# Masked softmax attention followed by a linear attention stage for batched sequences

A Trainium2 kernel in raw Bass, and a series of changes to it. Each change is traced through the code, then its result is given.

The kernel runs an attention phase and then a projection phase, each as one stream per engine, with raw semaphores ordering the engines. In the attention phase each row has four head groups, and each group's step has 16 turns in which the tensor engine issues score products for the next group's maxima, exponent scores that lag by `LAG` turns, and quarters of later projections. Projections, transposes of the next row and the transposed maxima share two PSUM work banks: `uses_of` sorts them by turn, `use` numbers them, `work_full` counts fills, and `take_bank` waits on `work_read` for the use two places earlier. The scalar engine takes exponentials and high parts, the vector engine takes maxima and low parts, the Pool engine adds probabilities, and the sync engine moves staged rows into `q_stack` and `k_stack`. Row loops are unrolled at both ends, with a hardware loop between.

## The inputs

The reference program's inputs, by name, type and shape:

~~~text
x: float32 [16, 512, 512]
cond_2048: float32 [16, 1024]
mask_BxS_ff1: float32 [16, 512]
mask_BxSx1_fk1: float32 [16, 512, 1]
L0_cond_norm_w: float32 [512]
L0_cond_norm_b: float32 [512]
L0_cond_q_w: float32 [512, 512]
L0_cond_q_b: float32 [512]
L0_cond_k_w: float32 [512, 512]
L0_cond_k_b: float32 [512]
L0_cond_v_w: float32 [512, 512]
L0_cond_v_b: float32 [512]
L0_cond_emb_w: float32 [1024, 1024]
L0_cond_emb_b: float32 [1024]
L0_cond_sb_norm_w: float32 [512]
L0_cond_sb_norm_b: float32 [512]
L0_cond_out_w: float32 [512, 512]
L0_cond_out_b: float32 [512]
L1_cond_ln_w: float32 [512]
L1_cond_ln_b: float32 [512]
L1_cond_Wq: float32 [512, 512]
L1_cond_bq: float32 [512]
L1_cond_Wk: float32 [512, 512]
L1_cond_bk: float32 [512]
L1_cond_Wv: float32 [512, 512]
L1_cond_bv: float32 [512]
L1_cond_W_emb: float32 [1024, 1024]
L1_cond_b_emb: float32 [1024]
L1_cond_ln2_w: float32 [512]
L1_cond_ln2_b: float32 [512]
L1_cond_W_out: float32 [512, 512]
L1_cond_b_out: float32 [512]
~~~

## The kernel

This version passes the check below. Parts that the changes do not touch are left out, as marked.

~~~python
from contextlib import ExitStack
import concourse.bass as bass
from concourse import mybir
F32 = mybir.dt.float32
F32R = mybir.dt.float32r
ALU = mybir.AluOpType
ACT = mybir.ActivationFunctionType
AXX = mybir.AxisListType.X
P = 128
T = 512
D = 512
TT = T // P
KT = D // P
DH0 = 32
HG = P // DH0
NG = KT
SLOTS = TT * HG
LAG = 3
H0 = NG * HG
DH1 = 64
H1 = D // DH1
TE = 1024
CT = TE // P
EPS = 1e-5
BIG = 1000000.0
DMA = 16
ROWS_MAX = 98
ROWS_EXP = 100
B_ROWS = 2 * (TE // P + 2 * KT) + 3 * KT
def by_head(features):
    return features.rearrange("p (j m) -> p m j", j=HG)
def as_by_head(features):
    return features.rearrange("p (m j) -> p m j", j=HG)
def high_of_weight(act, raw, row_scale, hi, hi_done, src=lambda w: w, dst=lambda w: w):
    for kt in range(KT):
        if row_scale is None:
            act.activation(dst(hi[:, kt, :]), src(raw[:, kt, :]), ACT.Copy).then_inc(hi_done, 1)
        else:
            act.activation(dst(hi[:, kt, :]), src(raw[:, kt, :]), ACT.Copy, scale=row_scale[:, kt:kt + 1]
                           ).then_inc(hi_done, 1)
def low_of_weight(dve, raw, row_scale, hi, lo, hi_done, lo_done, src=lambda w: w, dst=lambda w: w):
    for kt in range(KT):
        dve.wait_ge(hi_done, kt + 1)
        high = dst(hi[:, kt, :].bitcast(F32))
        if row_scale is None:
            last = dve.tensor_tensor(dst(lo[:, kt, :]), src(raw[:, kt, :]), high, ALU.subtract)
        else:
            last = dve.scalar_tensor_tensor(out=dst(lo[:, kt, :]), in0=src(raw[:, kt, :]),
                                            scalar=row_scale[:, kt:kt + 1], in1=high,
                                            op0=ALU.mult, op1=ALU.subtract)
    last.then_inc(lo_done, 1)
class Shared:
    def __init__(self, nc, ctx, B):
        def sb(name, shape):
            return ctx.enter_context(nc.sbuf_tensor(name, shape, F32))
        self.ident = sb("ident", [P, P])
        self.film_a = [sb(f"film_a{i}", [P, KT, B]) for i in range(2)]
        self.film_b = [sb(f"film_b{i}", [P, KT, B]) for i in range(2)]
        self.mask1_col = sb("mask1_col", [P, TT, B])
        self.cols = sb("b_cols", [P, B_ROWS])
        self.eb = [self.cols[:, 16 * i:16 * i + 8] for i in range(2)]
        self.n2w = [self.cols[:, 16 * i + 8:16 * i + 12] for i in range(2)]
        self.n2b = [self.cols[:, 16 * i + 12:16 * i + 16] for i in range(2)]
        self.lnw, self.lnb, self.k_b = (self.cols[:, 32 + 4 * i:36 + 4 * i] for i in range(3))
def attention_phase(nc, shared, x, mask, mask1, norm_w, norm_b, q_w, q_b, k_w, k_b, v_w, v_b, cond, films, b_vectors,
                    yT_dram, sums_dram, mb_dram, mb1_dram):
    B = x.shape[0]
    with ExitStack() as ctx:
        def sb(name, shape, dt=F32):
            return ctx.enter_context(nc.sbuf_tensor(name, shape, dt))
        def bank(name):
            return ctx.enter_context(nc.psum_tensor(name, [P, 512], F32))
        def sem(name):
            return ctx.enter_context(nc.semaphore(name))
# ... lines 75 to 86 left out
        sums_stage = sb("sums_stage", [P, T])
        negmax = sb("negmax", [P, SLOTS])
        shift = sb("shift", [SLOTS, 2, P], F32R)
        ident = shared.ident
        head_sel = sb("head_sel", [P, NG, DH0])
# ... lines 92 to 114 left out
        mb = probs[0:B, 3, 1:3, :]
        nb_rep = probs[:, 3, 3, :].rearrange("p (k c) -> p k c", k=KT)
        stats = sb("stats", [P, TT, 6])
        mv = sb("mv", [P, TT, 2])
        var_eps = sb("var_eps", [P, TT])
        rstd = sb("rstd", [P, TT])
        minus_half = sb("minus_half", [P, TT])
        max_bank = [bank(f"max_bank{i}") for i in range(2)]
        exp_bank = [bank(f"exp_bank{i}") for i in range(2)]
        y_bank = bank("y_bank")
        sums_bank = bank("sums_bank")
        work_bank = [bank(f"work_bank{i}") for i in range(2)]
        ident_zero, ident_done = sem("ident_zero"), sem("ident_done")
        norm_in, bias_in, mask_in = sem("norm_in"), sem("bias_in"), sem("mask_in")
        cond_in, b_rows_in, emb_in = sem("cond_in"), sem("b_rows_in"), sem("emb_in")
        cond_act, cond_turned, condT_done = sem("cond_act"), sem("cond_turned"), sem("condT_done")
        film_full, film_copied, row_sel_done = sem("film_full"), sem("film_copied"), sem("row_sel_done")
        film_made, film_step = sem("film_made"), sem("film_step")
        ones_set, ones_in, head_sel_zero = sem("ones_set"), sem("ones_in"), sem("head_sel_zero")
        w_in = {n: sem(f"w{n}_in") for n in "qkv"}
        cols_made, cols_done = sem("cols_made"), sem("cols_done")
        nb_rep_done = sem("nb_rep_done")
        w_hi_done, w_split = {n: sem(f"w{n}_hi_done") for n in "qkv"}, sem("w_split")
        bias_made, bias_full, v_bias_done = sem("bias_made"), sem("bias_full"), sem("v_bias_done")
        bias_turned, bias_done = sem("bias_turned"), sem("bias_done")
        mb_step, mb_stored = sem("mb_step"), sem("mb_stored")
        x_in, ln_stats = sem("x_in"), sem("ln_stats")
        rstd_done, xhat_done = sem("rstd_done"), sem("xhat_done")
        work_full, work_read = sem("work_full"), sem("work_read")
        hi_done = sem("hi_done")
        stack_in = [sem(f"stack_in{g}") for g in range(NG)]
        shift_hi, shift_in = sem("shift_hi"), [sem(f"shift_in{g}") for g in range(NG)]
        max_full, max_done = sem("max_full"), sem("max_done")
        exp_full, exp_done = sem("exp_full"), sem("exp_done")
        probs_added, pv_done = sem("probs_added"), sem("pv_done")
        v_done, v_added = sem("v_done"), sem("v_added")
        y_read, y_stored = sem("y_read"), [sem(f"y_stored{i}") for i in range(2)]
        sums_full, sums_read, sums_stored = sem("sums_full"), sem("sums_read"), sem("sums_stored")
        def projections(g, last):
            early, late = (8, 9, 10, 11), (13, 14, 15, 15)
            pair = [("q", "q", (g + 2) % NG, (0, 1, 2, 3)), ("k", "k", (g + 2) % NG, (4, 5, 6, 7))]
            if g == 0:
                return pair + [("v2", "v", 2, early), ("v3", "v", 3, late)]
            if g == 1:
                return [("q", "q", 3, (0, 1, 2, 3)), ("k", "k", 3, (4, 5, 6, 7))]
            if last:
                return []
            if g == 2:
                return pair + [("q1", "q", 1, late)]
            return [("k", "k", 1, (0, 1, 2, 3)), ("v0", "v", 0, (5, 7, 8, 9)), ("v1", "v", 1, late)]
        X_TURNS = (9, 11, 13, 14)
        MAX_TURN = 12
        def uses_of(g, last):
            at = [(slots[0], name) for name, _, _, slots in projections(g, last)]
            if g == 1 and not last:
                at += [(k, f"x{tt}") for tt, k in enumerate(X_TURNS)]
            if not last or g < NG - 1:
                at += [(MAX_TURN, "m")]
            return [name for _, name in sorted(at)]
        FIRST_USES = [f"x{tt}" for tt in range(TT)] + ["q0", "k0", "q1", "k1", "m", "v0", "v1"]
        USES = sum(len(uses_of(g, False)) for g in range(NG))
        assert USES % 2 == 0
        def maxima(k):
            return range(min(k * 3 // 2, SLOTS), min((k + 1) * 3 // 2, SLOTS))
        def exp_of(b, g, k):
            if k >= LAG:
                return b, g, k - LAG
            return (b, g - 1, k - LAG + SLOTS) if g else (b - 1, NG - 1, k - LAG + SLOTS)
        def use(b, g, what, last=False):
            n = len(FIRST_USES) + sum(len(uses_of(h, last)) for h in range(g)) + uses_of(g, last).index(what)
            return n, b * USES + n
        def step_of(b, g):
            return b * NG + g
        STACK_DMAS = 2 * 3 + 1
        order = {n: dict(src=by_head, dst=as_by_head) if n in "qk" else {} for n in "qkv"}
        def add_probs(eng, s, mt, first=False):
            eng.wait_ge(exp_done, SLOTS * s + HG * (mt + 1))
            if mt == 1:
                if not first:
                    eng.wait_ge(sums_full, s)
                so_far = probs[:, 0, :, :]
            else:
                eng.wait_ge(probs_added, (TT - 1) * s + mt - 1)
                so_far = probs_sum[:, :, :]
            eng.tensor_tensor(probs_sum[:, :, :], so_far, probs[:, mt, :, :], ALU.add
                               ).then_inc(probs_added, 1)
        block = ctx.enter_context(nc.Block())
        @block.sync
        def _(sp):
            sp.dma_start(x_sb[:, :, :], x[0].rearrange("(t p) d -> p t d", p=P)).then_inc(x_in, DMA)
            for i, src in enumerate((norm_w, norm_b)):
                sp.dma_start(small_rows[KT * i:KT * (i + 1), :], src.rearrange("(t p) -> t p", p=P)
                             ).then_inc(norm_in, DMA)
            def load_weight(n, w):
                sp.dma_start(w_raw[n], w.rearrange("(t p) n -> p t n", p=P)).then_inc(w_in[n], DMA)
            def load_emb(i, part):
                sp.dma_start(emb[i][part], films[i][part * 2 * P:(part + 1) * 2 * P, :]
                             .rearrange("(c p) n -> p c n", p=P)).then_inc(emb_in, DMA)
            load_weight("q", q_w)
            sp.dma_start(mask_full, mask).then_inc(mask_in, DMA)
            sp.dma_start(mb1_full, mask1).then_inc(mask_in, DMA)
            load_weight("k", k_w)
            sp.dma_start(cond_rows, cond).then_inc(cond_in, DMA)
            for dst, src in ((raw_bias[:, 0, :], q_b), (raw_bias[:, 1, :], k_b), (v_bias[:, :], v_b)):
                sp.dma_start(dst, src.partition_broadcast(P)).then_inc(bias_in, DMA)
            load_weight("v", v_w)
            at = 0
            for v in b_vectors:
                n = v.shape[0] // P
                sp.dma_start(b_rows[at:at + n, :], v.rearrange("(t p) -> t p", p=P)).then_inc(b_rows_in, DMA)
                at += n
            sp.wait_ge(mb_step, 6)
            sp.dma_start(mb_dram, mb).then_inc(mb_stored, DMA)
            sp.dma_start(mb1_dram, mb1_full).then_inc(mb_stored, DMA)
            sp.wait_ge(mb_stored, 2 * DMA)
            def mask_rows(b, g):
                sp.dma_start(k_stack[96:98, g, :, :].bitcast(F32),
                             mb_dram[b].unsqueeze(1).broadcast_to([2, HG, T])).then_inc(stack_in[g], DMA)
            def stack(n, g):
                parts = {"q": (0, 1, 0), "k": (0, 0, 1)}[n]
                dst = {"q": q_stack, "k": k_stack}[n]
                for row, part in enumerate(parts):
                    sp.dma_start(dst[DH0 * row:DH0 * row + DH0, g, :, :].bitcast(F32),
                                 stage[n][:, part, :].bitcast(F32)).then_inc(stack_in[g], DMA)
            def shift_rows(b, g, count):
                sp.wait_ge(work_read, count)
                for part in range(2):
                    sp.dma_start(q_stack[ROWS_MAX + part:ROWS_MAX + part + 1, g, :, :].bitcast(F32),
                                 shift[:, part, :].bitcast(F32)).then_inc(shift_in[g], DMA)
            sp.wait_ge(ones_set, 1)
            for rows in (q_stack[96:98, :, :, :], k_stack[98:100, :, :, :]):
                sp.dma_start(rows.bitcast(F32).rearrange("p g j t -> p (g j) t"),
                             ones.unsqueeze(1).broadcast_to([2, NG * HG, T])).then_inc(ones_in, DMA)
            mask_rows(0, 0)
            mask_rows(0, 1)
            sp.wait_ge(work_full, TT)
            load_emb(0, 0)
            for i in range(2):
                sp.wait_ge(w_split, i + 1)
                sp.wait_ge(bias_made, i + 1)
                load_emb(0, 1 + i)
            sp.wait_ge(cols_made, 3)
            load_emb(0, 3)
            for g in range(2):
                for i, n in enumerate("qk"):
                    sp.wait_ge(work_read, TT + 2 * g + i + 1)
                    stack(n, g)
            sp.wait_ge(film_full, 1)
            sp.wait_ge(w_split, 3)
            sp.wait_ge(bias_made, 3)
            for part in range(4):
                load_emb(1, part)
            shift_rows(0, 0, FIRST_USES.index("m") + 1)
            def step(b, g, last=False, first=False):
                def copied(name):
                    sp.wait_ge(work_read, use(b, g, name, last)[1] + 1)
                has_next = not last or g < NG - 2
                s_b, s_g = (b, g + 2) if g + 2 < NG else (b + 1, g + 2 - NG)
                if has_next:
                    if not (first and g + 2 < NG):
                        sp.wait_ge(exp_full, SLOTS * (step_of(b, g) - 1))
                    mask_rows(s_b, s_g)
                if g == 2 and not last:
                    sp.wait_ge(work_full, use(b, 1, f"x{TT - 1}")[1] + 1)
                    if not (type(b) is int and b + 2 >= B):
                        load_x(b + 2)
                if has_next and g < NG - 1:
                    copied("q")
                    stack("q", s_g)
                if not (first and g == 0):
                    store_y(b, g - 1) if g else store_y(b - 1, NG - 1)
                if has_next:
                    copied("k")
                    stack("k", s_g)
                if g == 0 and not first:
                    store_sums(b - 1)
                if not last or g < NG - 1:
                    n_b, n_g = (b, g + 1) if g + 1 < NG else (b + 1, 0)
                    shift_rows(n_b, n_g, use(b, g, "m", last)[1] + 1)
                if g == 2 and not last:
                    sp.wait_ge(exp_full, SLOTS * step_of(b, g))
                    copied("q1")
                    stack("q", 1)
            def load_x(b):
                sp.dma_start(x_sb[:, :, :], x[b].rearrange("(t p) d -> p t d", p=P)).then_inc(x_in, DMA)
            def store_y(b, g):
                sp.wait_ge(y_read, step_of(b, g) + 1)
                sp.dma_start(yT_dram[b].rearrange("(j g l) t -> g j l t", j=HG, g=NG)[g], y_stage[:, g % 2, :]).then_inc(y_stored[g % 2], DMA)
            def store_sums(b):
                sp.wait_ge(sums_read, b + 1)
                for j in range(HG):
                    sp.dma_start(sums_dram[b][NG * j:NG * j + NG, :], sums_stage[DH0 * j:DH0 * j + NG, :]
                                 ).then_inc(sums_stored, DMA)
            sp.wait_ge(film_full, 2)
            load_x(1)
            for g in range(NG):
                step(0, g, first=True)
            with sp.Fori(1, B - 2) as b:
                for g in range(NG):
                    step(b, g)
            for g in range(NG):
                step(B - 2, g)
            for g in range(NG):
                step(B - 1, g, last=True)
            store_y(B - 1, NG - 1)
            store_sums(B - 1)
            for i in range(2):
                sp.wait_ge(y_stored[i], DMA * B * NG // 2)
            sp.wait_ge(sums_stored, DMA * HG * B)
        @block.gpsimd
        def _(pool):
            pool.memset(minus_half[:, :], -0.5).then_inc(ident_zero, 1)
            pool.memset(ident[:, :], 0.0).then_inc(ident_zero, 1)
            pool.wait_ge(ident_zero, 2)
            pool.affine_select(out=ident[:, :], in_=ident[:, :], compare_op=ALU.not_equal, fill=1.0,
                               base=0, pattern=[[-1, P]], channel_multiplier=1).then_inc(ident_done, 1)
            def inverse_deviation(b):
                pool.wait_ge(ln_stats, 3 * (b + 1))
                if not (type(b) is int and b == 0):
                    pool.wait_ge(xhat_done, TT * b)
                pool.tensor_tensor(rstd[:, :], var_eps[:, :], minus_half[:, :], ALU.pow).then_inc(rstd_done, 1)
            def step(b, g, first=False, last=False):
                s = step_of(b, g)
                if last and g == NG - 1:
                    return
                add_probs(pool, s, 1, first)
                add_probs(pool, s, 2)
                if g == 0 and not last:
                    inverse_deviation(b + 1)
                add_probs(pool, s, 3)
            inverse_deviation(0)
            for g in range(NG):
                step(0, g, first=(g == 0))
            with pool.Fori(1, B - 1) as b:
                for g in range(NG):
                    step(b, g)
            for g in range(NG):
                step(B - 1, g, last=True)
        @block.tensor
        def _(pe):
# ... lines 355 to 363 left out
            def take_bank(n):
                static, number = n
                if static >= 2:
                    pe.wait_ge(work_read, number - 1)
                return work_bank[static % 2][:, :]
            def project_quarter(what, g, out, kt, first, stop):
# ... lines 370 to 382 left out
            def max_scores(b, g, m, first=False):
# ... lines 384 to 386 left out
                if not (first and m < 2):
                    pe.wait_ge(max_done, SLOTS * step_of(b, g) + m - 1)
                pe.matmul(max_bank[m % 2][:, :], q_stack[0:ROWS_MAX, g, j, nt * P:(nt + 1) * P],
                          k_stack[0:ROWS_MAX, g, j, :], start=True, stop=True).then_inc(max_full, 1)
            def transpose_max(b, g, number):
                out = take_bank(number)
                pe.wait_ge(max_done, SLOTS * (step_of(b, g) + 1))
                pe.transpose(out[0:SLOTS, 0:P], negmax[:, :], ident[:, :]).then_inc(work_full, 1)
            def exp_scores(b, g, k, first=False):
                mt, j = k // HG, k % HG
                if k == 0:
                    pe.wait_ge(shift_in[g], 2 * DMA * (b + 1))
                if not (first and k < 2):
                    pe.wait_ge(exp_done, SLOTS * step_of(b, g) + k - 1)
                pe.matmul(exp_bank[k % 2][:, :], k_stack[0:ROWS_EXP, g, j, mt * P:(mt + 1) * P],
                          q_stack[0:ROWS_EXP, g, j, :], start=True, stop=True).then_inc(exp_full, 1)
            def weigh_values(b, g, mt):
                s = step_of(b, g)
                pe.wait_ge(exp_done, SLOTS * s + HG * (mt + 1))
                pe.wait_ge(v_done, TT * b + mt + 1)
                if mt == 0 and not (type(s) is int and s == 0):
# ... lines 408 to 413 left out
            def sum_probs(b, g):
                s = step_of(b, g)
                pe.wait_ge(probs_added, (TT - 1) * (s + 1))
                if type(s) is int and s == 0:
                    pe.wait_ge(film_step, 2)
# ... lines 419 to 460 left out
            def project(what, g, number):
                out = take_bank((number, number))
                for kt in range(KT):
                    project_quarter(what, g, out, kt, kt == 0, kt == KT - 1)
            pe.wait_ge(nb_rep_done, 1)
            for i, what in enumerate("qk"):
                bias_product(what, exp_bank[i])
                if i == 0:
                    pe.wait_ge(work_read, TT)
                pe.wait_ge(w_split, i + 1)
                project(what, 0, TT + i)
# ... lines 472 to 482 left out
            pe.wait_ge(cols_done, 3)
            for m in range(SLOTS):
                max_scores(0, 0, m, first=True)
                if m == 2:
# ... lines 487 to 510 left out
            def step(b, g, last=False, first=False):
                banks = {}
                has_next = not last or g < NG - 1
                n_b, n_g = (b, g + 1) if g + 1 < NG else (b + 1, 0)
                for k in range(SLOTS):
                    if not (first and g == 0 and k < LAG):
                        exp_slot(*exp_of(b, g, k), first and g == 0)
                    if first and g == 0 and k == LAG:
                        film_columns(1)
                    if has_next:
                        for m in maxima(k)[:1]:
                            max_scores(n_b, n_g, m)
                        if k == MAX_TURN:
                            transpose_max(n_b, n_g, use(b, g, "m", last))
                    for name, what, tile, slots in projections(g, last):
                        for kt in range(KT):
                            if slots[kt] != k:
                                continue
                            if name == "q" and kt == 0 and g == 2:
                                pe.wait_ge(work_read, use(b, 1, f"x{TT - 1}")[1] + 1)
                            if kt == 0:
                                banks[name] = take_bank(use(b, g, name, last))
                            project_quarter(what, tile, banks[name], kt, kt == 0, kt == KT - 1)
                    if g == 1 and not last and k in X_TURNS:
                        tt = X_TURNS.index(k)
                        pe.wait_ge(xhat_done, TT * (b + 1) + tt + 1)
                        transpose_x(tt, use(b, 1, f"x{tt}"))
                    if has_next:
                        for m in maxima(k)[1:]:
                            max_scores(n_b, n_g, m)
# ... lines 541 to 545 left out
            for g in range(NG):
                step(B - 1, g, last=True)
            for e in range(SLOTS - LAG, SLOTS):
                exp_slot(B - 1, NG - 1, e)
            weigh_values(B - 1, NG - 1, TT - 1)
            sum_probs(B - 1, NG - 1)
        @block.scalar
        def _(act):
# ... lines 554 to 562 left out
            def mask_value(b, mt, number):
                act.wait_ge(work_read, number + 1)
                act.activation(v_sb[:, mt, :], v_sb[:, mt, :], ACT.Copy, scale=mask_scale(b, mt)
                               ).then_inc(v_done, 1)
            def mask_scale(b, mt):
                return mask_col[:, mt, bass.ds(b, 1)]
            def exp(b, g, k, first=False):
                mt, j = k // HG, k % HG
                s = step_of(b, g)
                act.wait_ge(exp_full, SLOTS * s + k + 1)
                if j == 0 and not first:
                    act.wait_ge(pv_done, TT * (s - 1) + mt + 1)
                    act.wait_ge(probs_added, (TT - 1) * (s - 1) + max(mt, 1))
                act.activation(probs[:, mt, j, :], exp_bank[k % 2][:, :], ACT.Exp).then_inc(exp_done, 1)
            def copy_y(b, g):
                s = step_of(b, g)
                act.wait_ge(pv_done, TT * (s + 1))
                if not (type(b) is int and b == 0 and g < 2):
# ... lines 581 to 587 left out
            def high_of_w(n):
                act.wait_ge(w_in[n], DMA)
                high_of_weight(act, w_raw[n], nw, w_hi[n], w_hi_done[n], **order[n])
# ... lines 591 to 621 left out
            def step(b, g, last=False, first=False):
                for k in range(SLOTS):
                    if not (first and g == 0 and k < LAG):
                        exp_slot(*exp_of(b, g, k), first and g == 0)
                    for name, what, tile, slots in projections(g, last):
                        if k == slots[-1] and what in "qk":
# ... lines 628 to 631 left out
                            high_of(what, tile, number, static)
                    if g == 1 and not last and k in X_TURNS:
                        tt = X_TURNS.index(k)
                        static, number = use(b, 1, f"x{tt}")
                        high_of_x(tt, number, static)
                    if k == 12 and (g == 0 or (g == NG - 1 and not last)):
                        mt = 2 if g == 0 else 0
                        mask_value(b if g == 0 else b + 1, mt, use(b, g, f"v{mt}", last)[1])
                if g == 0 or (g == NG - 1 and not last):
                    mt = 3 if g == 0 else 1
                    mask_value(b if g == 0 else b + 1, mt, use(b, g, f"v{mt}", last)[1])
# ... lines 643 to 647 left out
            for g in range(NG):
                step(B - 1, g, last=True)
            for e in range(SLOTS - LAG, SLOTS):
                exp_slot(B - 1, NG - 1, e)
            copy_y(B - 1, NG - 1)
            copy_sums(B - 1)
        @block.vector
        def _(dve):
# ... lines 656 to 672 left out
            def low_of_x(tt, static, hi_count):
                dve.wait_ge(hi_done, hi_count)
                cols = slice(tt * P, (tt + 1) * P)
                dve.tensor_tensor(xT_lo[:, :, cols], work_bank[static % 2][:, :].rearrange("p (k t) -> p k t", k=KT),
                                  xT_hi[:, :, cols].bitcast(F32), ALU.subtract).then_inc(work_read, 1)
            def low_of(what, g, static, hi_count):
                dve.wait_ge(hi_done, hi_count)
                dve.scalar_tensor_tensor(out=stage[what][:, 1, :], in0=work_bank[static % 2][:, :],
                                         scalar=bias[what][:, g:g + 1], in1=stage[what][:, 0, :].bitcast(F32),
                                         op0=ALU.add, op1=ALU.subtract).then_inc(work_read, 1)
            def add_value_bias(b, mt, static, number):
                dve.wait_ge(work_full, number + 1)
                if not (type(b) is int and b == 0):
                    dve.wait_ge(pv_done, TT * (step_of(b, 0) - 1) + mt + 1)
                dve.tensor_tensor(v_sb[:, mt, :], work_bank[static % 2][:, :], v_bias[:, :], ALU.add
                                  ).then_inc(work_read, 1)
            def maximum(b, g, m):
                dve.wait_ge(max_full, SLOTS * step_of(b, g) + m + 1)
                dve.tensor_reduce(negmax[:, m:m + 1], max_bank[m % 2][:, :], AXX, ALU.max, negate=True
                                  ).then_inc(max_done, 1)
            def split_shift(b, g, static, number):
                s = step_of(b, g)
                dve.wait_ge(work_full, number + 1)
                if not (type(s) is int and s == 0):
                    p_b, p_g = (b, g - 1) if g else (b - 1, NG - 1)
                    dve.wait_ge(shift_in[p_g], 2 * DMA * (p_b + 1))
                dve.tensor_copy(shift[:, 0, :], work_bank[static % 2][0:SLOTS, 0:P]).then_inc(shift_hi, 1)
                dve.wait_ge(shift_hi, s + 1)
                dve.tensor_tensor(shift[:, 1, :], work_bank[static % 2][0:SLOTS, 0:P],
                                  shift[:, 0, :].bitcast(F32), ALU.subtract).then_inc(work_read, 1)
            dve.memset(ones, 1.0).then_inc(ones_set, 1)
            dve.memset(head_sel[:, :, :], 0.0).then_inc(head_sel_zero, 1)
# ... lines 705 to 728 left out
            def low_of_w(n):
                low_of_weight(dve, w_raw[n], nw, w_hi[n], w_lo[n], w_hi_done[n], w_split, **order[n])
# ... lines 731 to 759 left out
            def by_row(column):
                return column.unsqueeze(2).broadcast_to([P, KT, B])
# ... lines 762 to 771 left out
            n -= 1
            for m in range(SLOTS):
                maximum(0, 0, m)
                if m == 6:
# ... lines 776 to 798 left out
            HIGHS = 2 * NG + TT
            def high_count(b, g, name):
                of_row = [(h, n) for h in range(NG) for n in uses_of(h, False) if n[0] in "qkx"]
                return TT + 4 + HIGHS * b + of_row.index((g, name)) + 1
            def step(b, g, last=False):
                has_next = not last or g < NG - 1
                n_b, n_g = (b, g + 1) if g + 1 < NG else (b + 1, 0)
                for k in range(SLOTS):
                    if has_next:
                        for m in maxima(k):
                            maximum(n_b, n_g, m)
# ... lines 810 to 812 left out
                    if g == 1 and not last and 3 <= k < 3 + TT:
                        normalise_x(b + 1, [k - 3])
                    if g == 1 and not last and k - 1 in X_TURNS:
                        tt = X_TURNS.index(k - 1)
                        low_of_x(tt, use(b, 1, f"x{tt}")[0], high_count(b, 1, f"x{tt}"))
                    if k == 11 and (g == 0 or (g == NG - 1 and not last)):
                        mt = 2 if g == 0 else 0
                        add_value_bias(b if g == 0 else b + 1, mt, *use(b, g, f"v{mt}", last))
                    if has_next and k == MAX_TURN:
                        split_shift(n_b, n_g, *use(b, g, "m", last))
                    if g == 0 and not last and k == 13:
# ... lines 824 to 826 left out
                if g == 2 and not last:
                    low_of("q", 1, use(b, g, "q1")[0], high_count(b, g, "q1"))
                if g == 0 or (g == NG - 1 and not last):
                    mt = 3 if g == 0 else 1
                    add_value_bias(b if g == 0 else b + 1, mt, *use(b, g, f"v{mt}", last))
# ... lines 832 to 838 left out
            for mt in range(1, TT):
                add_probs(dve, step_of(B - 1, NG - 1), mt)
def projection_phase(nc, shared, x, out0_w, out0_b, q_w, q_b, k_w, v_w, v_b, out1_w, out1_b, yT_dram, sums_dram,
                     mb_dram, out):
    B = x.shape[0]
    SILUS = KT - 1
    with ExitStack() as ctx:
        def sb(name, shape, dt=F32):
            return ctx.enter_context(nc.sbuf_tensor(name, shape, dt))
        def sem(name):
            return ctx.enter_context(nc.semaphore(name))
        WEIGHTS = ("out0", "q", "k", "v", "out1")
# ... lines 851 to 854 left out
        def tiles(area, i):
            return area[:, i, :].rearrange("p (t n) -> p t n", t=TT)
# ... lines 857 to 885 left out
        RING = 6
        work_bank = [ctx.enter_context(nc.psum_tensor(f"b_work{i}", [P, 512], F32)) for i in range(RING)]
        sums_bank = ctx.enter_context(nc.psum_tensor("b_sums_bank", [P, 512], F32))
        att_bank = ctx.enter_context(nc.psum_tensor("b_att_bank", [P, 512], F32))
# ... lines 890 to 908 left out
        def tiles_of(letters):
            return [(c, tile) for c in letters for tile in range(TILES)]
        TILES = 4
        ORDER = tiles_of("KLAVMSH") + [("Q", 0), ("Q", 1)] + tiles_of("C") + [("Q", 2), ("Q", 3)] + tiles_of("XJY")
        FIRST = "ASCX"
        def order_of(kind):
            return [u for u in ORDER if not (kind == "first" and u[0] in "LM" or kind == "last" and u[0] in FIRST)]
        PER_ROW = len(ORDER)
        assert PER_ROW % RING == 0
        def use(kind, b, what, tile):
            if kind == "start":
                n = TILES * FIRST.index(what) + tile
                return n, n
            if kind == "end":
                n = len(order_of("last")) + TILES * "LM".index(what) + tile
            else:
                n = order_of(kind).index((what, tile))
            n += TILES * len(FIRST) - (0 if kind == "first" else TILES * 2)
            return n, PER_ROW * b + n
        def bank(u):
            return work_bank[u[0] % RING][:, :]
        def reads(b, u):
            return (PER_ROW // RING) * b + u[0] // RING
        def wait_read(eng, kind, b, what, tile):
            u = use(kind, b, what, tile)
            eng.wait_ge(bank_read[u[0] % RING], reads(b, u) + 1)
# ... lines 935 to 940 left out
        def film_columns(film, kt, b):
            return film[:, kt, bass.ds(b, 1)]
        block = ctx.enter_context(nc.Block())
        @block.sync
        def _(sp):
            def load_y(b):
                sp.dma_start(yT_sb, yT_dram[b].rearrange("(g p) t -> p g t", p=P)).then_inc(y_in, DMA)
                sp.dma_start(sums_sb[:, :], sums_dram[b]).then_inc(y_in, DMA)
            def load_x(b, tt):
                sp.dma_start(x_sb[:, tt, :], x[b][tt * P:(tt + 1) * P, :]).then_inc(x_in[tt], DMA)
            def load_mask_bias(b):
                sp.dma_start(mask_bias[:, :], mb_dram[b].partition_broadcast(P)).then_inc(mask_bias_in, DMA)
            def load_weight(n, w):
                sp.dma_start(w_raw[n], w.rearrange("(t p) n -> p t n", p=P)).then_inc(w_in[n], DMA)
            load_y(0)
            load_weight("out0", out0_w)
            load_weight("k", k_w)
            for tt in range(TT):
                load_x(0, tt)
            for n, v in (("out0", out0_b), ("q", q_b), ("v", v_b), ("out1", out1_b)):
                sp.dma_start(rows[n][:, :], v.partition_broadcast(P)).then_inc(rows_in, DMA)
            load_mask_bias(0)
            load_weight("v", v_w)
            load_weight("q", q_w)
            load_weight("out1", out1_w)
            sp.wait_ge(work_full, use("start", 0, "A", TT - 1)[1] + 1)
            load_y(1)
            def iteration(kind, b, more=True):
                if kind != "last":
                    for g in range(NG):
                        wait_read(sp, kind, b, "K", g)
                    load_mask_bias(b + 1)
                    if more:
                        sp.wait_ge(work_full, use(kind, b, "A", TT - 1)[1] + 1)
                        load_y(b + 2)
                for tt in range(TT + 1):
                    if kind != "first" and tt < TT:
                        store(kind, b, b - 1, tt)
                    if kind != "last" and tt:
                        sp.wait_ge(hat_done["x1"], TT * b + tt)
                        sp.wait_ge(result_biased, TT * b + tt)
                        load_x(b + 1, tt - 1)
            def store(kind, b, row, tt):
                wait_read(sp, kind, b, "M", tt)
                sp.dma_start(out[row][tt * P:(tt + 1) * P, :], result[:, tt, :]).then_inc(stored[tt], DMA)
            iteration("first", 0)
            with sp.Fori(1, B - 2) as b:
                iteration("mid", b)
            iteration("mid", B - 2, more=False)
            iteration("last", B - 1)
            for tt in range(TT):
                store("end", B - 1, B - 1, tt)
            for tt in range(TT):
                sp.wait_ge(stored[tt], DMA * B)
# ... lines 995 to 1007 left out
            def weights(n):
                return w_hi[n], w_lo[n]
# ... lines 1010 to 1050 left out
            def V(kind, b):
                for tt in range(TT):
                    by_position(kind, b, "V", tt, x1T, weights("v"))
# ... lines 1054 to 1057 left out
            def Q(kind, b, tiles):
                for tt in tiles:
                    by_position(kind, b, "Q", tt, x1T, weights("q"))
# ... lines 1061 to 1144 left out
        def _(act):
            def silus(kind, b, what, film, row, count, tiles=range(KT)):
                for kt in tiles:
                    u = use(kind, b, what, kt)
                    act.wait_ge(work_full, u[1] + 1)
                    if kt == 0 and kind != "start":
                        act.wait_ge(sT_lo_done, count)
                    if kt == KT - 1:
                        act.wait_ge(sT_lo_done, count + 1)
                    act.activation(silu[:, kt % SILUS, :], bank(u), ACT.Silu, scale=film_columns(film_a[film], kt, row),
                                   bias=film_columns(film_b[film], kt, row)).then_inc(bank_read[u[0] % RING], 1)
            def copies(kind, b, what, dst, last_reader):
                for i in range(4):
                    u = use(kind, b, what, i)
                    act.wait_ge(work_full, u[1] + 1)
                    act.activation(dst(i), bank(u), ACT.Copy
                                   ).then_inc(bank_read[u[0] % RING] if last_reader else x1T_hi_done, 1)
            def high_of_w(n):
                act.wait_ge(w_in[n], DMA)
                high_of_weight(act, w_raw[n], None if n in ("out0", "out1") else shared.lnw, w_hi[n], w_hi_done[n])
            high_of_w("out0")
            high_of_w("k")
            silus("start", 0, "S", 0, 0, 0)
            for n in ("v", "q", "out1"):
                high_of_w(n)
            copies("start", 0, "X", lambda i: x1T_hi[:, i, :], False)
            def iteration(kind, b):
                for g in range(NG):
                    if g == NG - 1 and kind != "first":
                        silus(kind, b, "L", 1, b - 1, KT * 2 * b, range(0, 2))
                    act.wait_ge(k_max_done, NG * b + g + 1)
                    act.activation(ekT[:, g, :], ekT[:, g, :], ACT.Exp, bias=kmax[:, g:g + 1],
                                   accum_out=ksum[:, g:g + 1]).then_inc(k_exp_done, 1)
                if kind != "first":
                    silus(kind, b, "L", 1, b - 1, KT * 2 * b, range(2, KT))
                for tt in range(TT):
                    wait_read(act, kind, b, "V", tt)
                    act.activation(v_sb[:, tt, :], v_sb[:, tt, :], ACT.Copy, scale=mask_col[:, tt, bass.ds(b, 1)]
                                   ).then_inc(v_done, 1)
                if kind != "last":
                    silus(kind, b, "S", 0, b + 1, KT * (2 * b + 1))
                copies(kind, b, "H", lambda i: ek[:, i, :], True)
                for tt in range(TT):
                    act.wait_ge(q_shifted, TT * b + tt + 1)
                    act.activation(q_sb[:, tt, :], q_sb[:, tt, :], ACT.Exp).then_inc(q_exp_done, 1)
                if kind != "last":
                    copies(kind, b, "X", lambda i: x1T_hi[:, i, :], False)
                copies(kind, b, "J", lambda i: eqT[:, i, :], True)
            iteration("first", 0)
            with act.Fori(1, B - 1) as b:
                iteration("mid", b)
            iteration("last", B - 1)
            silus("end", B - 1, "L", 1, B - 1, KT * (2 * B - 1))
        @block.gpsimd
        def _(pool):
            def inverse_deviation(n, row):
                pool.wait_ge(ln_step[n], 3 * (row + 1))
                pool.tensor_tensor(rstd[n][:, :], var_eps[n][:, :], minus_half[:, :], ALU.pow).then_inc(rstd_done[n], 1)
# ... lines 1203 to 1254 left out
            def full(u):
                dve.wait_ge(work_full, u[1] + 1)
            def read(u):
                return bank_read[u[0] % RING]
# ... lines 1259 to 1319 left out
            def k_max(kind, b, g):
                wait_read(dve, kind, b, "K", g)
                dve.tensor_reduce(kmax[:, g:g + 1], ekT[:, g, :], AXX, ALU.max, negate=True).then_inc(k_max_done, 1)
# ... lines 1323 to 1338 left out
            def low_of_w(n):
                low_of_weight(dve, w_raw[n], None if n in ("out0", "out1") else shared.lnw, w_hi[n], w_lo[n],
                              w_hi_done[n], w_split)
# ... lines 1342 to 1424 left out
_NAMES = ["x", "cond_2048", "mask_BxS_ff1", "mask_BxSx1_fk1", "L0_cond_norm_w", "L0_cond_norm_b", "L0_cond_q_w",
# ... lines 1426 to 1429 left out
def build(nc, i, out):
    B = i["x"].shape[0]
    yT_dram = nc.dram_tensor("yT_scratch", (B, D, T), F32, kind="Internal").ap()
    sums_dram = nc.dram_tensor("sums_scratch", (B, NG * HG, T), F32, kind="Internal").ap()
    mb0_dram = nc.dram_tensor("mask_bias0_scratch", (B, 2, T), F32, kind="Internal").ap()
    mb1_dram = nc.dram_tensor("mask_bias1_scratch", (B, T), F32, kind="Internal").ap()
# ... lines 1436 to 1448 left out
def kernel(**inputs):
# ... lines 1450 to 1454 left out
    for name in _NAMES:
        a = np.ascontiguousarray(inputs[name])
        arrays[f"in_{name}"] = a
        aps[name] = nc.dram_tensor(f"in_{name}", a.shape, mybir.dt.from_np(a.dtype), kind="ExternalInput").ap()
    out = nc.dram_tensor("out_x", arrays["in_x"].shape, F32, kind="ExternalOutput").ap()
# ... lines 1460 to 1463 left out
~~~

## The check

Each version is built for the chip and then run in the instruction-level simulator with its race detector on. The run must end, and the outputs must be finite and agree with the reference within bounds. A version can fail by a data race (a PSUM bank conflict among them), a semaphore race, a deadlock, NaN or inf, wrong values, a read of memory that it has not written, or a refusal by the build. The simulator fills memory that was never written with NaN and refuses most reads of bytes that still belong to an earlier tile.

## Change 1, to the kernel above

~~~diff
--- before.py
+++ after.py
@@ -156,13 +156,13 @@
             if g == 0:
                 return pair + [("v2", "v", 2, early), ("v3", "v", 3, late)]
             if g == 1:
-                return [("q", "q", 3, (0, 1, 2, 3)), ("k", "k", 3, (4, 5, 6, 7))]
+                return [("q", "q", 3, (0, 1, 2, 3)), ("k", "k", 3, (4, 5, 7, 9))]
             if last:
                 return []
             if g == 2:
                 return pair + [("q1", "q", 1, late)]
             return [("k", "k", 1, (0, 1, 2, 3)), ("v0", "v", 0, (5, 7, 8, 9)), ("v1", "v", 1, late)]
-        X_TURNS = (9, 11, 13, 14)
+        X_TURNS = (10, 11, 13, 14)
         MAX_TURN = 12
         def uses_of(g, last):
             at = [(slots[0], name) for name, _, _, slots in projections(g, last)]
~~~

The change spreads the `k` projection of `g == 1` over turns 4, 5, 7 and 9 and moves `X_TURNS` to (10, 11, 13, 14). Two things are to be checked: whether the last `k` quarter reads `xT_hi` and `xT_lo` before `x0` overwrites them, and whether `low_of_x` and `split_shift` raise `work_read` in the order of `uses_of` around turn 12.

`project_quarter` issues k's last quarter on turn 9, and `transpose_x` for x0 comes on turn 10 of the same tensor queue, where matmuls complete in program order. k is use 17 in bank 1; x0 is use 18 in bank 0, and its `take_bank` asks for 17 reads, through q. The scalar engine calls `high_of` for k on turn 9 and `high_of_x` for x0 on turn 10; `low_of_x` for x0 runs on the vector engine's turn 11. Both x0 calls consume a fill that ends after k's reads of `xT_hi` and `xT_lo`, so the overwrite is behind them.

`uses_of` sorts turns 10, 11, 12, 13, 14 into x0 18, x1 19, m 20, x2 21, x3 22. The vector engine reads x0 on turn 11, x1 on turn 12, then m on turn 12 because `split_shift` stands below `low_of_x`, then x2 on 14 and x3 on 15. That is the numbered order. m waits for 19 reads (through x0), x2 for 20 (x1) and x3 for 21 (m); each is an earlier turn's read, and `maxima` is empty from turn 11 on.

Verdict: it passes the check.

Result: the version passed the check.

## Change 2, to the kernel above

~~~diff
--- before.py
+++ after.py
@@ -162,7 +162,7 @@
             if g == 2:
                 return pair + [("q1", "q", 1, late)]
             return [("k", "k", 1, (0, 1, 2, 3)), ("v0", "v", 0, (5, 7, 8, 9)), ("v1", "v", 1, late)]
-        X_TURNS = (9, 11, 13, 14)
+        X_TURNS = (8, 10, 13, 14)
         MAX_TURN = 12
         def uses_of(g, last):
             at = [(slots[0], name) for name, _, _, slots in projections(g, last)]
@@ -291,10 +291,6 @@
                 if not last or g < NG - 1:
                     n_b, n_g = (b, g + 1) if g + 1 < NG else (b + 1, 0)
                     shift_rows(n_b, n_g, use(b, g, "m", last)[1] + 1)
-                if g == 2 and not last:
-                    sp.wait_ge(exp_full, SLOTS * step_of(b, g))
-                    copied("q1")
-                    stack("q", 1)
             def load_x(b):
                 sp.dma_start(x_sb[:, :, :], x[b].rearrange("(t p) d -> p t d", p=P)).then_inc(x_in, DMA)
             def store_y(b, g):
~~~

The change moves `X_TURNS` to (8, 10, 13, 14) and deletes the block in the sync `step` that waits on `exp_full` and `work_read` and then calls `stack("q", 1)`. Two things are to be checked: whether the transposes and `m` fill and free `work_bank` in the order of `uses_of`, and whether `q_stack` group 1 and `stack_in[1]` still receive every row's transfers.

Group 1 of row 0 now numbers q 16, k 17, x0 18, x1 19, m 20, x2 21, x3 22, on turns 0, 4, 8, 10, 12, 13, 14. The vector engine reads x0 on turn 9, x1 on 11, m on 12, x2 on 14 and x3 on 15. m asks for 19 reads, x2 for 20 and x3 for 21, each met by an earlier turn. The banks keep the order.

`if has_next and g < NG - 1` stacks q for groups 2, 3 and 0 only. At `g == 3` group 1 gets `mask_rows` and `stack("k", s_g)`. Row 0 gave `stack_in[1]` 7 × 16 = 112; row 1 gives 4 × 16, so it stops at 176. `STACK_DMAS` is 7, so row 1 needs 224.

In `step(1, 0)`, turn 0, the tensor engine holds at `max_scores(1, 1, 0)`, ahead of q's projection. The vector engine opens that turn waiting for `max_full` at 16 × 5 + 1 = 81. The sync engine sits in `copied("q")`, wanting `work_read` at 32, which the vector engine raises only later. Its next transfer on `stack_in[1]` is `mask_rows(2, 1)`, three steps on. The circle is closed.

Verdict: it deadlocks.

Result: the version deadlocked.

~~~text
DeadlockException: Deadlock detected!
simulate(): machine quiescent with 7 timeline(s) still parked — deadlock:
  Core 0: DVE waits for PE, PE waits for SP, SP waits for DVE.
  The program has branches, so an instruction said to be still to come may never run.
  Core 0: DVE is stuck at I-4125 (TensorReduce, kernel.py:687): max_full (Sem152) is 80 and must be >= 81. PE I-1484 (Matmult, kernel.py:385) would add 1, but comes 1 instruction after I-7687, where PE is stuck; 111 more instructions would add to it.
  Core 0: PE is stuck at I-7687 (FusedRegOps, just before kernel.py:385): stack_in1 (Sem144) is 176 and must be >= 224. SP I-322 (DMACopy, kernel.py:231) would add 16, but comes 58 instructions after I-196, where SP is stuck; 7 more instructions would add to it.
[cut]
~~~

## Change 3, to the kernel above

~~~diff
--- before.py
+++ after.py
@@ -156,13 +156,13 @@
             if g == 0:
                 return pair + [("v2", "v", 2, early), ("v3", "v", 3, late)]
             if g == 1:
-                return [("q", "q", 3, (0, 1, 2, 3)), ("k", "k", 3, (4, 5, 6, 7))]
+                return [("q", "q", 3, (0, 1, 2, 3)), ("k", "k", 3, (5, 6, 7, 8))]
             if last:
                 return []
             if g == 2:
                 return pair + [("q1", "q", 1, late)]
             return [("k", "k", 1, (0, 1, 2, 3)), ("v0", "v", 0, (5, 7, 8, 9)), ("v1", "v", 1, late)]
-        X_TURNS = (9, 11, 13, 14)
+        X_TURNS = (9, 10, 11, 13)
         MAX_TURN = 12
         def uses_of(g, last):
             at = [(slots[0], name) for name, _, _, slots in projections(g, last)]
~~~

The change moves the `k` projection of `g == 1` to turns 5 to 8 and sets `X_TURNS` to (9, 10, 11, 13), so that `x2` precedes `m`. Two things are to be checked: whether `work_read` rises for `x2` before `m` on the vector engine at turn 12, and whether the last `k` quarter reads `xT_hi` and `xT_lo` before `x0` overwrites them.

Sorted by turn, group 1 of row 0 is q 16, k 17, x0 18, x1 19, x2 20, m 21, x3 22. On the vector engine x2 meets `k - 1 in X_TURNS` on turn 12, and that call stands above `split_shift`, so `work_read` rises for x2 and then for m. m lies in bank 1 and its `take_bank` asks for 20 reads, through x1, which is read on turn 11. Hence m's fill does not wait for x2's read, and `split_shift` can get its `work_full`. x3 asks for 21, through x2.

k's quarters run on turns 5 to 8 and x0 is transposed on turn 9. Matmuls complete in program order, so x0's fill, from which the high and low parts are taken, ends after k's last read of `xT_hi` and `xT_lo`.

x0 asks only for 17 reads, through q, so score 14, issued behind x0 on turn 9, is not held by k. x1 on turn 10 does ask for k's read, but scores 13, 14 and 15 are all issued ahead of it, so the vector engine's maxima cannot block that read.

Verdict: it passes the check.

Result: the version passed the check.

## Change 4, on top of change 1

~~~diff
--- before.py
+++ after.py
@@ -156,7 +156,7 @@
             if g == 0:
                 return pair + [("v2", "v", 2, early), ("v3", "v", 3, late)]
             if g == 1:
-                return [("q", "q", 3, (0, 1, 2, 3)), ("k", "k", 3, (4, 5, 7, 9))]
+                return [("q", "q", 3, (0, 1, 3, 4)), ("k", "k", 3, (5, 7, 8, 9))]
             if last:
                 return []
             if g == 2:
~~~

The change moves the quarters of the `g == 1` projections to turns 0, 1, 3 and 4 for `q` and 5, 7, 8 and 9 for `k`. Two things are to be checked: whether `q`, `k` and `x0` still complete on `work_full` and `hi_done` in the order of `uses_of`, and whether the last `k` quarter reads `xT_hi` and `xT_lo` before `x0` overwrites them.

`uses_of` sorts by first quarter: q 0, k 5, x0 10, giving uses 16, 17 and 18 in row 0. q closes on turn 4, before k opens on turn 5; k closes on turn 9, before x0 on turn 10. The tensor engine therefore completes them in numbered order, and `work_full` rises so. The scalar engine's `k == slots[-1]` calls `high_of` on turns 4 and 9, and `high_of_x` for x0 follows on turn 10, which is the order `high_count` lists: q, k, x0.

k's last quarter and x0's transpose are on one queue, turns 9 and 10, and matmuls complete in program order. x0 fills bank 0 while k's sum is in bank 1, and the new `xT_hi` and `xT_lo` are taken from x0's finished fill. The k quarter has read both by then.

The bank waits also close. x0 asks for 17 reads, through q. x1 on turn 11 asks for 18, through k; the last score, 15, is issued at the head of turn 10 and `maxima(11)` is empty, so no maximum holds the vector engine behind x1.

Verdict: it passes the check.

Result: the version passed the check.
